# GNN edge stage: the softmax weights and decay factors of `chunk_parts` move from SBUF to PSUM

A Trainium2 kernel in raw Bass, reviewed for correctness before it was run.

## The reference

~~~python
import numpy as np
import jax
import jax.numpy as jnp
def _softmax(x, axis=-1):
    return jax.nn.softmax(x, axis=axis)
def _gelu(x):
    return jax.nn.gelu(x, approximate=True)
def _silu(x):
    return jax.nn.silu(x)
def _sigmoid(x):
    return jax.nn.sigmoid(x)
def _layernorm(x, axis=-1, eps=1e-05):
    m = jnp.mean(x, axis=axis, keepdims=True)
    v = jnp.var(x, axis=axis, keepdims=True)
    return (x - m) / jnp.sqrt(v + eps)
def _scatter_add(tgt, idx, src, axis=0):
    return tgt.at[idx].add(src)
def _segment_sum(src, seg, n):
    return jax.ops.segment_sum(src, seg, n)
kernel_name = 'mk_gps_d1_gnn_r8_913955'
def setup_inputs(seed: int=0):
    np.random.seed(seed)
    _w = jnp.asarray
    def _rec_inputs():
        import jax
        import jax.numpy as jnp
        _gk = jax.random.key(seed)
        x = -0.0003713 + 1 * jax.random.normal(jax.random.fold_in(_gk, 1), (6250, 256), jnp.float32)
        src = jax.random.randint(jax.random.fold_in(_gk, 2), (100000,), 0, 6250, jnp.int32)
        dst = jax.random.randint(jax.random.fold_in(_gk, 3), (100000,), 0, 6250, jnp.int32)
        _o = jnp.argsort(dst, stable=True)
        src = src[_o]
        dst = dst[_o]
        return (x, src, dst)
    x, src, dst = _rec_inputs()
    def _L0_gnn_setup():
        import jax, jax.numpy as jnp
        import numpy as np
        N = 6250
        E = 100000
        DIN = 256
        DOUT = 64
        H = 4
        NEG_SLOPE = 0.01
        key = jax.random.key(seed)
        k0, k1, k2, k3, k4 = jax.random.split(key, 5)
        h = jax.random.normal(k0, (N, DIN), dtype=jnp.float32)
        src = jax.random.randint(k1, (E,), 0, N)
        dst = jax.random.randint(k2, (E,), 0, N)
        W = jax.random.normal(k3, (H, DOUT, DIN), dtype=jnp.float32) * np.float32(np.sqrt(2.0) * np.sqrt(2.0 / (DIN + DOUT)))
        att = jax.random.normal(k4, (H, 2 * DOUT), dtype=jnp.float32) * np.float32(np.sqrt(2.0) * np.sqrt(2.0 / (2 * DOUT + 1)))
        return {'h': h, 'src': src, 'dst': dst, 'W': W, 'att': att}
    _L0_gnn_all = _L0_gnn_setup()
    _L0_gnn_in = {k: v for k, v in _L0_gnn_all.items() if k in ('W', 'att')}
    del _L0_gnn_all
    def _L0_mix_setup():
        import jax, jax.numpy as jnp
        import numpy as np
        HEADS = 8
        DIM_HEAD = 32
        SCALE = DIM_HEAD ** (-0.5)
        EPS = 1e-05
        def _layernorm_gamma(x, gamma):
            mu = jnp.mean(x, axis=-1, keepdims=True)
            var = jnp.var(x, axis=-1, keepdims=True)
            return (x - mu) * jax.lax.rsqrt(var + EPS) * gamma
        key = jax.random.key(seed)
        k1, k2, k3 = jax.random.split(key, 3)
        B, N, D = (8, 2048, 256)
        hidden = HEADS * DIM_HEAD
        x = jax.random.normal(k1, (B, N, D), dtype=jnp.float32)
        Wqkv = jax.random.normal(k2, (D, 3 * hidden), dtype=jnp.float32) * D ** (-0.5)
        Wout = jax.random.normal(k3, (hidden, D), dtype=jnp.float32) * hidden ** (-0.5)
        gamma = jnp.ones((D,), dtype=jnp.float32)
        return {'x': x, 'Wqkv': Wqkv, 'Wout': Wout, 'gamma': gamma}
    _L0_mix_all = _L0_mix_setup()
    _L0_mix_in = {k: v for k, v in _L0_mix_all.items() if k in ('Wqkv', 'Wout', 'gamma')}
    del _L0_mix_all
    def _L0_ffn_setup():
        import jax, jax.numpy as jnp
        import numpy as np
        B, N, D = (16, 512, 256)
        NUM_EXPERTS, TOP_K, HEADS = (4, 2, 4)
        N_EDGES = 131072
        LN_EPS = 1e-05
        def _layernorm(x, g, b):
            mu = x.mean(-1, keepdims=True)
            var = ((x - mu) ** 2).mean(-1, keepdims=True)
            return (x - mu) * jax.lax.rsqrt(var + LN_EPS) * g + b
        def _forward(x, edge_index, W_gat, att_src, att_dst, b_gat, ln_gamma, ln_beta, W1, b1, W2, b2):
            Bc, Nc, Dc = x.shape
            M = Bc * Nc
            x_flat = x.reshape(M, Dc)
            h = (x_flat @ W_gat).reshape(M, HEADS, NUM_EXPERTS)
            loops = jnp.arange(M, dtype=edge_index.dtype)
            src = jnp.concatenate([edge_index[0], loops])
            dst = jnp.concatenate([edge_index[1], loops])
            a_src = (h * att_src).sum(-1)
            a_dst = (h * att_dst).sum(-1)
            e = jax.nn.leaky_relu(a_src[src] + a_dst[dst], negative_slope=0.2)
            e_max = jax.ops.segment_max(e, dst, num_segments=M)
            ee = jnp.exp(e - e_max[dst])
            denom = jax.ops.segment_sum(ee, dst, num_segments=M)
            alpha = ee / (denom[dst] + 1e-16)
            msg = h[src] * alpha[:, :, None]
            agg = jax.ops.segment_sum(msg, dst, num_segments=M).reshape(M, HEADS * NUM_EXPERTS) + b_gat
            scores = _layernorm(agg, ln_gamma, ln_beta).reshape(M, HEADS, NUM_EXPERTS).mean(1)
            scores = scores.reshape(Bc, Nc, NUM_EXPERTS)
            topk_s, topk_i = jax.lax.top_k(scores, TOP_K)
            w = jax.nn.softmax(topk_s, axis=-1)
            out = jnp.zeros_like(x)
            for ei in range(NUM_EXPERTS):
                g = jnp.where(topk_i == ei, w, 0.0).sum(-1)
                hh = jax.nn.gelu(x @ W1[ei] + b1[ei], approximate=False)
                out = out + g[..., None] * (hh @ W2[ei] + b2[ei])
            return out
        key = jax.random.key(seed)
        ks = jax.random.split(key, 8)
        s = 0.05
        return {'x': jax.random.normal(ks[0], (B, N, D), jnp.float32), 'W_gat': jax.random.normal(ks[1], (D, HEADS * NUM_EXPERTS), jnp.float32) * s, 'att_src': jax.random.normal(ks[2], (HEADS, NUM_EXPERTS), jnp.float32) * s, 'att_dst': jax.random.normal(ks[3], (HEADS, NUM_EXPERTS), jnp.float32) * s, 'b_gat': jnp.zeros((HEADS * NUM_EXPERTS,), jnp.float32), 'ln_gamma': jnp.ones((HEADS * NUM_EXPERTS,), jnp.float32), 'ln_beta': jnp.zeros((HEADS * NUM_EXPERTS,), jnp.float32), 'W1': jax.random.normal(ks[4], (NUM_EXPERTS, D, 2 * D), jnp.float32) * s, 'b1': jnp.zeros((NUM_EXPERTS, 2 * D), jnp.float32), 'W2': jax.random.normal(ks[5], (NUM_EXPERTS, 2 * D, D), jnp.float32) * s, 'b2': jnp.zeros((NUM_EXPERTS, D), jnp.float32), 'edge_index': jax.random.randint(ks[6], (2, N_EDGES), 0, B * N, jnp.int32)}
    _L0_ffn_all = _L0_ffn_setup()
    _L0_ffn_in = {k: v for k, v in _L0_ffn_all.items() if k in ('W_gat', 'att_src', 'att_dst', 'b_gat', 'ln_gamma', 'ln_beta', 'W1', 'b1', 'W2', 'b2', 'edge_index')}
    del _L0_ffn_all
    return {'x': x, 'src': src, 'dst': dst, 'L0_gnn_W': _L0_gnn_in['W'], 'L0_gnn_att': _L0_gnn_in['att'], 'L0_mix_Wqkv': _L0_mix_in['Wqkv'], 'L0_mix_Wout': _L0_mix_in['Wout'], 'L0_mix_gamma': _L0_mix_in['gamma'], 'L0_ffn_W_gat': _L0_ffn_in['W_gat'], 'L0_ffn_att_src': _L0_ffn_in['att_src'], 'L0_ffn_att_dst': _L0_ffn_in['att_dst'], 'L0_ffn_b_gat': _L0_ffn_in['b_gat'], 'L0_ffn_ln_gamma': _L0_ffn_in['ln_gamma'], 'L0_ffn_ln_beta': _L0_ffn_in['ln_beta'], 'L0_ffn_W1': _L0_ffn_in['W1'], 'L0_ffn_b1': _L0_ffn_in['b1'], 'L0_ffn_W2': _L0_ffn_in['W2'], 'L0_ffn_b2': _L0_ffn_in['b2'], 'L0_ffn_edge_index': _L0_ffn_in['edge_index']}
def reference(x, src, dst, L0_gnn_W, L0_gnn_att, L0_mix_Wqkv, L0_mix_Wout, L0_mix_gamma, L0_ffn_W_gat, L0_ffn_att_src, L0_ffn_att_dst, L0_ffn_b_gat, L0_ffn_ln_gamma, L0_ffn_ln_beta, L0_ffn_W1, L0_ffn_b1, L0_ffn_W2, L0_ffn_b2, L0_ffn_edge_index):
    import jax
    import jax.numpy as jnp
    def _L0_gnn_ref(h, src, dst, W, att):
        import jax, jax.numpy as jnp
        import numpy as np
        N = 6250
        E = 100000
        DIN = 256
        DOUT = 64
        H = 4
        NEG_SLOPE = 0.01
        z = jnp.einsum('ni,hoi->hno', h, W)
        a_src, a_dst = (att[:, :DOUT], att[:, DOUT:])
        e_src = jnp.einsum('hno,ho->hn', z, a_src)
        e_dst = jnp.einsum('hno,ho->hn', z, a_dst)
        e = e_src[:, src] + e_dst[:, dst]
        e = jnp.where(e > 0, e, NEG_SLOPE * e)
        def per_head(e_h, z_h):
            m = jax.ops.segment_max(e_h, dst, num_segments=N)
            m = jnp.where(jnp.isfinite(m), m, 0.0)
            ex = jnp.exp(e_h - m[dst])
            den = jax.ops.segment_sum(ex, dst, num_segments=N)
            alpha = ex / jnp.maximum(den[dst], jnp.float32(1e-16))
            return jax.ops.segment_sum(alpha[:, None] * z_h[src], dst, num_segments=N)
        out = jax.vmap(per_head)(e, z)
        return jnp.transpose(out, (1, 0, 2)).reshape(N, H * DOUT)
    def _L0_mix_ref(x, Wqkv, Wout, gamma):
        import jax, jax.numpy as jnp
        import numpy as np
        HEADS = 8
        DIM_HEAD = 32
        SCALE = DIM_HEAD ** (-0.5)
        EPS = 1e-05
        def _layernorm_gamma(x, gamma):
            mu = jnp.mean(x, axis=-1, keepdims=True)
            var = jnp.var(x, axis=-1, keepdims=True)
            return (x - mu) * jax.lax.rsqrt(var + EPS) * gamma
        B, N, D = x.shape
        qkv = x @ Wqkv
        q, k, v = jnp.split(qkv, 3, axis=-1)
        def to_heads(t):
            return t.reshape(B, N, HEADS, DIM_HEAD).transpose(0, 2, 1, 3)
        q, k, v = map(to_heads, (q, k, v))
        q = jax.nn.softmax(q, axis=-1) * SCALE
        k = jax.nn.softmax(k, axis=2)
        context = jnp.einsum('bhnd,bhne->bhde', k, v)
        out = jnp.einsum('bhde,bhnd->bhne', context, q)
        out = out.transpose(0, 2, 1, 3).reshape(B, N, HEADS * DIM_HEAD)
        out = out @ Wout
        return _layernorm_gamma(out, gamma)
    def _L0_ffn_ref(x, W_gat, att_src, att_dst, b_gat, ln_gamma, ln_beta, W1, b1, W2, b2, edge_index):
        import jax, jax.numpy as jnp
        import numpy as np
        B, N, D = (16, 512, 256)
        NUM_EXPERTS, TOP_K, HEADS = (4, 2, 4)
        N_EDGES = 131072
        LN_EPS = 1e-05
        def _layernorm(x, g, b):
            mu = x.mean(-1, keepdims=True)
            var = ((x - mu) ** 2).mean(-1, keepdims=True)
            return (x - mu) * jax.lax.rsqrt(var + LN_EPS) * g + b
        def _forward(x, edge_index, W_gat, att_src, att_dst, b_gat, ln_gamma, ln_beta, W1, b1, W2, b2):
            Bc, Nc, Dc = x.shape
            M = Bc * Nc
            x_flat = x.reshape(M, Dc)
            h = (x_flat @ W_gat).reshape(M, HEADS, NUM_EXPERTS)
            loops = jnp.arange(M, dtype=edge_index.dtype)
            src = jnp.concatenate([edge_index[0], loops])
            dst = jnp.concatenate([edge_index[1], loops])
            a_src = (h * att_src).sum(-1)
            a_dst = (h * att_dst).sum(-1)
            e = jax.nn.leaky_relu(a_src[src] + a_dst[dst], negative_slope=0.2)
            e_max = jax.ops.segment_max(e, dst, num_segments=M)
            ee = jnp.exp(e - e_max[dst])
            denom = jax.ops.segment_sum(ee, dst, num_segments=M)
            alpha = ee / (denom[dst] + 1e-16)
            msg = h[src] * alpha[:, :, None]
            agg = jax.ops.segment_sum(msg, dst, num_segments=M).reshape(M, HEADS * NUM_EXPERTS) + b_gat
            scores = _layernorm(agg, ln_gamma, ln_beta).reshape(M, HEADS, NUM_EXPERTS).mean(1)
            scores = scores.reshape(Bc, Nc, NUM_EXPERTS)
            topk_s, topk_i = jax.lax.top_k(scores, TOP_K)
            w = jax.nn.softmax(topk_s, axis=-1)
            out = jnp.zeros_like(x)
            for ei in range(NUM_EXPERTS):
                g = jnp.where(topk_i == ei, w, 0.0).sum(-1)
                hh = jax.nn.gelu(x @ W1[ei] + b1[ei], approximate=False)
                out = out + g[..., None] * (hh @ W2[ei] + b2[ei])
            return out
        return _forward(x, edge_index, W_gat, att_src, att_dst, b_gat, ln_gamma, ln_beta, W1, b1, W2, b2)
    xn = _layernorm(x, axis=-1)
    x = x + _L0_gnn_ref(xn, src, dst, L0_gnn_W, L0_gnn_att) + _L0_mix_ref(xn[None], L0_mix_Wqkv, L0_mix_Wout, L0_mix_gamma)[0]
    x = x + _L0_ffn_ref(_layernorm(x, axis=-1)[None], L0_ffn_W_gat, L0_ffn_att_src, L0_ffn_att_dst, L0_ffn_b_gat, L0_ffn_ln_gamma, L0_ffn_ln_beta, L0_ffn_W1, L0_ffn_b1, L0_ffn_W2, L0_ffn_b2, L0_ffn_edge_index)[0]
    return x
_drawn_inputs = setup_inputs
def setup_inputs(seed=0):
    import zlib
    import numpy as np
    out = dict(_drawn_inputs(seed))
    spreads = {'L0_mix_gamma': (1.0, 0.2),
     'L0_ffn_b_gat': (0.0, 0.1),
     'L0_ffn_ln_gamma': (1.0, 0.2),
     'L0_ffn_ln_beta': (0.0, 0.1),
     'L0_ffn_b1': (0.0, 0.1),
     'L0_ffn_b2': (0.0, 0.1)}
    factors = {}
    for name, (base, spread) in spreads.items():
        noise = np.random.default_rng([zlib.crc32(name.encode()), seed]).standard_normal(out[name].shape)
        drawn = base * np.exp(spread * noise) if base else spread * noise
        out[name] = jnp.asarray(drawn.astype(out[name].dtype))
    for name, factor in factors.items():
        out[name] = (out[name] * factor).astype(out[name].dtype)
    return out
~~~

## The kernel before

This version passed the check below.

Parts that the change does not touch are left out, as marked.

~~~python
from contextlib import ExitStack
import concourse.bass as bass
from concourse import mybir
P = 128
N = 6250
NT = (N + P - 1) // P
NPAD = NT * P
LAST = N - (NT - 1) * P
D = 256
H = 4
EPS = 1e-5
NEG = -1.0e30
NOWHERE = 1 << 20
HIS = 64
MIX_HEADS, MIX_DIM = 8, 32
EXPERTS, HIDDEN = 4, 512
FFN_BLOCK = 7
Y_SLOTS = 3
F32 = mybir.dt.float32
BF16 = mybir.dt.bfloat16
FP16 = mybir.dt.float16
I32 = mybir.dt.int32
ALU = mybir.AluOpType
ACT = mybir.ActivationFunctionType
AX = mybir.AxisListType.X
# ... lines 26 to 33 left out
GNN = Graph("gnn", 100000, 784, 14, 256, 0.01)
FFN = Graph("ffn", 131072, 1024, 16, 16, 0.2)
ROW_BITS, PART_BITS = 10, 7
assert FFN.width == 1 << ROW_BITS and P == 1 << PART_BITS
DST_MAX, KEY_DST, KEY_SRC, KEY_BIAS = (1 << 13) - 1, 17, 4, 1 << 11
# ... lines 39 to 48 left out
def in_two_stages(eng, count, front, back):
    def step(t, i, s):
        front(t, i, s)
        if not first(t):
            back(t - 1, i - 1 if s == 0 else i, 1 - s)
    in_pairs(eng, count, step)
    back(count - 1, (count - 1) // 2, (count - 1) % 2)
def tile_rows(t):
    return LAST if isinstance(t, int) and t == NT - 1 else P
def heads(ap, per_head):
    return ap.unsqueeze(2).to_broadcast([P, H, per_head])
class Kernel:
# ... lines 61 to 65 left out
    def sb(self, stack, name, shape, dt=F32):
        return stack.enter_context(self.nc.sbuf_tensor(f"{self.part}_{name}", list(shape), dt))
    def several(self, stack, name, *shapes):
        sizes = [1] * len(shapes)
        for n, shape in enumerate(shapes):
# ... lines 71 to 82 left out
    def ps(self, stack, name, shape, dt=F32):
        return stack.enter_context(self.nc.psum_tensor(f"{self.part}_{name}", list(shape), dt))
    def sem(self, stack, name):
        sem = self.nc.alloc_semaphore(f"{self.part}_{name}")
# ... lines 87 to 94 left out
    def dram(self, name, shape, dt=F32):
        t = self.nc.dram_tensor(name, list(shape), dt, kind="Internal").ap()
        self.scratch[name] = t
        return t
    def setup(self):
# ... lines 100 to 102 left out
        self.below = self.sb(keep, "below", [P, P])
        self.start_rows = {g.name: self.sb(keep, f"start_rows_{g.name}", [P, NT, 1 + H]) for g in (GNN, FFN)}
        self.ed = {name: rows[:, :, 1:1 + H] for name, rows in self.start_rows.items()}
        self.seg_at = {g.name: self.sb(keep, f"seg_at_{g.name}", [P, NT + 1], I32) for g in (GNN, FFN)}
        self.end_at = {g.name: self.sb(keep, f"end_at_{g.name}", [P, NT + 7], I32) for g in (GNN, FFN)}
        self.carry_at = {g.name: self.sb(keep, f"carry_at_{g.name}", [P, NT + 7], I32) for g in (GNN, FFN)}
        self.counts = {g.name: self.sb(keep, f"counts_{g.name}", [P, HIS]) for g in (GNN, FFN)}
        self.edge_src = {g.name: self.sb(keep, f"src_{g.name}", [P, g.width + 2 * g.chunk], I32)
                         for g in (GNN, FFN)}
        self.row_dram = {"gnn": self.dram("gnn_rows", [NPAD, GNN.row]), "ffn": self.dram("ffn_rows", [NPAD, FFN.row])}
        self.qkv_dram = self.dram("qkv", [NPAD, 3 * D])
        self.seg_dram = {g.name: self.dram(f"seg_{g.name}", [P * g.width, 1 + H]) for g in (GNN, FFN)}
        self.state_dram = {g.name: self.dram(f"state_{g.name}", [P * g.width, g.state]) for g in (GNN, FFN)}
        self.carry_dram = {g.name: self.dram(f"carry_{g.name}", [P, g.state]) for g in (GNN, FFN)}
        self.kmax = self.sb(keep, "kmax", [P, D])
        ident, ones, below = self.ident, self.ones, self.below
        with ExitStack() as here:
# ... lines 120 to 130 left out
            def _(dve):
                for g in (GNN, FFN):
                    dve.memset(self.edge_src[g.name][:, :], 0)
                    dve.memset(self.start_rows[g.name][:, :, 0:1], 1.0)
                    dve.memset(self.end_at[g.name][:, NT:NT + 7], NOWHERE)
                    dve.memset(self.carry_at[g.name][:, NT:NT + 7], NOWHERE)
    def load_x(self, stack):
        nc, x = self.nc, self.io["x"]
        self.X = self.sb(stack, "X", [P, NT, D])
        X = self.X
        widest = max(g.width for g in (GNN, FFN)) * (1 + H)
        with ExitStack() as here:
            nothing = self.sb(here, "nothing", [P, widest])
# ... lines 144 to 150 left out
            def _(sp):
# ... lines 152 to 154 left out
                sp.wait_ge(zeroed, 1)
                for g in (GNN, FFN):
                    sp.dma_start(self.seg_dram[g.name].rearrange("(p w) c -> p (w c)", w=g.width),
                                 nothing[:, 0:g.width * (1 + H)]).then_inc(starts_out, 16)
                sp.wait_ge(loaded, 32)
                sp.wait_ge(starts_out, 32)
    def counting_parts(self, g, dst, stack):
        W = g.width
        U = 16
        full = g.edges // W
        padding = g.edges != P * W
        loads = 4 if padding else 1
        dst_i = self.sb(stack, "dst_i", [P, W], I32)
        part_i = self.sb(stack, "part_i", [P, W], I32)
# ... lines 169 to 171 left out
        oh_lo, oh_hi = self.sb(stack, "oh_lo", [P, 2, U, P], BF16), self.sb(stack, "oh_hi", [P, 2, U, HIS], BF16)
        hist = self.ps(stack, "hist", [P, 512])
        names = ("padded", "dst_loaded", "iota_made", "hot", "counted")
        padded, loaded, iota_made, hot, counted = (self.sem(stack, n) for n in names)
        class Steps:
            groups = W // U
            def sp_load(sp):
                if padding:
# ... lines 180 to 185 left out
                    sp.dma_start(dst_i[full:full + 1, 0:g.edges - full * W],
                                 dst[full * W:g.edges].rearrange("(p w) -> p w", p=1)).then_inc(loaded, 16)
                else:
                    sp.dma_start(dst_i[:, :], dst.rearrange("(p w) -> p w", w=W)).then_inc(loaded, 16)
            def sp_end(sp):
# ... lines 191 to 227 left out
    def segments(self, g):
        nc = self.nc
        W = g.width
        cnt = self.counts[g.name]
        with ExitStack() as here:
            (tot, run, base, nz, end, t1, t2, q1, q2) = self.several(
                here, "nodes_small",
                [P, HIS],
# ... lines 236 to 243 left out
            qi = self.sb(here, "qi", [P, NT], I32)
            pre, total = self.ps(here, "pre", [P, HIS]), self.ps(here, "total", [P, HIS])
            prefixed = self.sem(here, "prefixed")
            block = here.enter_context(nc.Block())
# ... lines 248 to 301 left out
    def norm_stats(self, stack):
# ... lines 303 to 305 left out
        with ExitStack() as here:
            (mv, st, mv7, eps, std) = self.several(
                here, "stat_parts",
                [P, NT, 2],
# ... lines 310 to 335 left out
    def project(self):
# ... lines 337 to 339 left out
        with ExitStack() as here:
# ... lines 341 to 344 left out
            wqkv = self.sb(here, "wqkv", [P, 2, 3 * D])
            (xn, xt) = self.several(
                here, "turned_rows",
                [P, 2, D],
                [P, 2, 2, P])
            (z_row, qkv, km) = self.several(
                here, "kmax_parts",
                [P, 2, D + 2 * H],
# ... lines 353 to 355 left out
            kdiag = self.sb(here, "kdiag", [P, 2, P])
            tp = self.ps(here, "tp", [P, 2, 512])
            pz, pqk = self.ps(here, "pz", [P, 2, 512]), self.ps(here, "pqk", [P, 2, 512])
            pv = self.ps(here, "pv", [P, 512])
            count = self.counting_parts(GNN, io["dst"], here)
            assert count.groups == NT
            names = ("att_clear", "w_loaded", "w_turned", "w_ready", "xn_ready", "turned", "xt_ready", "projected",
# ... lines 363 to 369 left out
            def _(sp):
# ... lines 371 to 382 left out
                def store(t, i, s):
                    sp.wait_ge(z_evac, t + 1)
                    sp.dma_start(self.row_dram["gnn"][bass.ds(t * P, P), :], z_row[:, s, 0:GNN.row]).then_inc(z_out[s], 16)
                    sp.wait_ge(qk_evac, t + 1)
                    sp.dma_start(self.qkv_dram[bass.ds(t * P, P), :], qkv[:, s, :]).then_inc(qkv_out[s], 16)
# ... lines 388 to 494 left out
    def mix(self):
        nc, io = self.nc, self.io
        ident, ones, kmax = self.ident, self.ones, self.kmax
        SCALE = MIX_DIM ** -0.5
        G = 7
        groups = NT // G
        assert groups * G == NT
        COUNTS = 4
        with ExitStack() as here:
            out = self.sb(here, "mix_out", [P, NT, D])
            count = self.counting_parts(FFN, io["L0_ffn_edge_index"][1, :], here)
            assert count.groups == COUNTS * (2 * groups + 2)
            (loaded, made, wout, gamma, bmask, ctx, rden, cw, qt, mx, sm, st, mv, mv7, std, eps) = self.several(
                here, "mix_parts",
                [P, 2, G * 2 * D],
# ... lines 510 to 523 left out
                [P, 1])
            pc = [self.ps(here, f"pc{j}", [P, 512]) for j in range(2)]
            pt, pm = self.ps(here, "pt", [P, 2, 512]), self.ps(here, "pm", [P, 2, 512])
            pd = [pt[:, j, 0:1] for j in range(2)]
            names = ("w_loaded", "shifted", "k_exp", "summed", "ctx_ready", "cw_made", "cw_ready", "q_shifted", "q_exp",
# ... lines 529 to 542 left out
            def some_counts(counting, eng, n):
                for v in range(COUNTS):
                    early = isinstance(n, int) and n + v < 2
                    counting(eng, n + v, 0 if early else 1, v % 2)
            def row(tensor, t):
                return tensor[:, bass.ds(t, 1), :].rearrange("p a d -> p (a d)")
            @block.sync
            def _(sp):
# ... lines 551 to 559 left out
                def load_q(g, i, s):
                    if first(i):
                        sp.wait_ge(summed, groups - (groups - 1 + s) % 2)
                    else:
                        sp.wait_ge(q_shifted, g - 1)
                    sp.dma_start(tiles(loaded[:, :, 0:G * D], s), self.qkv_dram[rows_of(g), 0:D]
# ... lines 566 to 575 left out
            def _(pool):
                count.pool_iota(pool)
                self.scatter_starts(GNN, pool, starts_out, lambda t: None)
            @block.tensor
            def _(pe):
                def context(g, i, s):
                    pe.wait_ge(k_exp, g + 1)
                    for u in range(G):
                        head = first(g) and u == 0
                        tail = isinstance(g, int) and g == groups - 1 and u == G - 1
                        rows = LAST if tail else P
                        for j in range(2):
                            cols = slice(j * P, (j + 1) * P)
# ... lines 589 to 597 left out
                for j in range(2):
                    mm = pe.matmul(pm[:, j, 0:D], ctx[:, j, :], wout[:, j, :], start=True, stop=True)
                mm.then_inc(cw_made, 1)
                pe.wait_ge(cw_ready, 1)
                some_counts(count.pe_count, pe, groups * COUNTS)
                def rows_out(g, i, s):
# ... lines 604 to 610 left out
                    for u in range(G):
# ... lines 612 to 617 left out
                        for j in range(2):
                            mm = pe.matmul(pm[:, slot, 0:D], qt[:, slot, j * P:(j + 1) * P], cw[:, j, :],
                                           start=(j == 0), stop=(j == 1))
                        mm.then_inc(mixed, 1)
# ... lines 622 to 626 left out
            def _(act):
# ... lines 628 to 631 left out
                def copies(g, s):
                    for u in range(G):
# ... lines 634 to 638 left out
                        act.wait_ge(mixed, t + 1)
                        act.activation(row(out, t), pm[:, slot, 0:D], ACT.Copy).then_inc(mix_evac, 1)
                def step(g, i, s):
                    act.wait_ge(q_shifted, g + 1)
# ... lines 643 to 650 left out
            def _(dve):
# ... lines 652 to 674 left out
                for j in range(2):
                    ins = dve.tensor_scalar(cw[:, j, :], pm[:, j, 0:D], rden[:, j:j + 1], SCALE, ALU.mult, ALU.mult)
                ins.then_inc(cw_ready, 1)
                def by_head(ap):
# ... lines 679 to 737 left out
    def sort_edges(self):
        nc, io = self.nc, self.io
        W, HALF = FFN.width, FFN.width // 2
# ... lines 741 to 743 left out
        with ExitStack() as here:
# ... lines 745 to 747 left out
            odd, turn = self.sb(here, "odd", [P, 2]), self.sb(here, "turn", [P, PART_BITS])
            tp = self.ps(here, "tp", [P, 2, HALF])
            placed, loaded, ready, turned, back = (self.sem(here, n) for n in ("placed", "loaded", "ready", "turned", "back"))
            block = here.enter_context(nc.Block())
            turns = 2 * (top - ROW_BITS)
            def row_stride(bit):
                return 4 << bit if bit < ROW_BITS - 2 else 1 << (bit - (ROW_BITS - 2))
            def half(h):
                return slice(h * HALF, (h + 1) * HALF)
# ... lines 757 to 788 left out
            def _(dve):
# ... lines 790 to 839 left out
                for k in range(ROW_BITS + 1, top + 1):
# ... lines 841 to 849 left out
                    for bit in bits_here:
                        if bit == bits_here[0] or bit == 0:
                            for h in range(2):
# ... lines 853 to 855 left out
                                if bit == 0:
                                    ins.then_inc(ready, 1)
                        else:
                            compare(now, slice(0, W), 1 << bit)
                        dve.drain()
# ... lines 861 to 863 left out
                    for bit in range(ROW_BITS - 1, -1, -1):
# ... lines 865 to 868 left out
                        elif bit > 0 or k == top:
                            compare(now, slice(0, W), row_stride(bit))
                        else:
                            break
                        dve.drain()
                        now = 1 - now
                by_place = self.edge_src["ffn"][:, 0:W].rearrange("p (h l) -> p l h", h=4)
                dve.tensor_scalar(by_place, keys[now][:, :].bitcast(I32).rearrange("p (l h) -> p l h", h=4), KEY_SRC, DST_MAX,
                                  ALU.logical_shift_right, ALU.bitwise_and)
    def scatter_starts(self, g, pool, scattered, ready):
        bound = pool.to_reg(P * g.width - 1)
        for t in range(NT):
            ready(t)
            pool.indirect_dma_start(
                out=self.seg_dram[g.name][:, :],
                out_offset=bass.IndirectOffsetOnAxis(ap=self.seg_at[g.name][:, t:t + 1], axis=0),
                in_=self.start_rows[g.name][:, t, :], in_offset=None, bounds_check=bound, oob_is_err=False) \
                .then_inc(scattered, 16)
        pool.wait_ge(scattered, 16 * NT)
    def starts(self, g, stack):
        nc = self.nc
        W = g.width
        ident, ones = self.ident, self.ones
        seg_dram = self.seg_dram[g.name]
        neg = self.sb(stack, "neg", [P, W])
        ed = self.sb(stack, "ed_edge", [P, H, W])
        whole, whole_neg = self.sb(stack, "whole", [P, 1]), self.sb(stack, "whole_neg", [P, 1])
        diag = self.sb(stack, "diag", [P, P])
        whole_row = self.sb(stack, "whole_row", [H, P])
        self.neg, self.ed_edge, self.whole_neg = neg, ed, whole_neg
        with ExitStack() as mine:
            (seg, same, last, chain, carry_in, lastt) = self.several(
                mine, "start_parts",
                [P, W, 1 + H],
                [P, W],
                [P, H],
                [H, P + 1],
                [P, H],
                [H, P])
            pa, pb = self.ps(mine, "pa", [P, P]), self.ps(mine, "pb", [P, P])
            names = ("seg_loaded", "last_ready", "spread", "chained", "turned")
            seg_loaded, last_ready, spread, chained, turned = (self.sem(mine, n) for n in names)
            block = mine.enter_context(nc.Block())
            @block.sync
            def _(sp):
                sp.dma_start(seg[:, :, :].rearrange("p w c -> p (w c)"), seg_dram.rearrange("(p w) c -> p (w c)", w=W)) \
                  .then_inc(seg_loaded, 16)
                sp.wait_ge(seg_loaded, 16)
            @block.vector
            def _(dve):
                dve.wait_ge(seg_loaded, 16)
                dve.tensor_scalar(neg[:, :], seg[:, :, 0], NEG, None, ALU.mult)
                dve.tensor_scalar(same[:, :], seg[:, :, 0], -1.0, 1.0, ALU.mult, ALU.add)
                dve.tensor_reduce(whole[:, :], seg[:, :, 0], AX, ALU.max)
                dve.drain()
                dve.tensor_scalar(whole[:, :], whole[:, :], -1.0, 1.0, ALU.mult, ALU.add)
                for h in range(H):
                    dve.tensor_tensor_scan(ed[:, h, :], same[:, :], seg[:, :, 1 + h], 0.0, ALU.mult, ALU.add)
                dve.drain()
                dve.tensor_copy(last[:, :], ed[:, :, W - 1])
                dve.tensor_scalar(whole_neg[:, :], whole[:, :], -NEG, NEG, ALU.mult, ALU.add)
                dve.tensor_scalar(diag[:, :], ident[:, :], whole[:, 0:1], None, ALU.mult)
                dve.drain()
                dve.sem_inc(last_ready, 1)
                dve.wait_ge(spread, 1)
                dve.tensor_copy(whole_row[:, :], pb[0:H, :])
                dve.tensor_copy(lastt[:, :], pa[0:H, :])
                dve.memset(chain[:, 0:1], 0.0)
                dve.drain()
                dve.tensor_tensor_scan(chain[:, 1:P + 1], whole_row[:, :], lastt[:, :], 0.0, ALU.mult, ALU.add).then_inc(chained, 1)
                dve.wait_ge(turned, 1)
                dve.tensor_copy(carry_in[:, :], pa[:, 0:H])
                dve.drain()
                for h in range(H):
                    dve.tensor_tensor_scan(ed[:, h, :], same[:, :], seg[:, :, 1 + h], carry_in[:, h:h + 1], ALU.mult, ALU.add)
            @block.tensor
            def _(pe):
                pe.wait_ge(last_ready, 1)
                pe.transpose(pa[0:H, :], last[:, :], ident[:, :])
                pe.matmul(pb[0:H, :], ones[:, 0:H], diag[:, :], start=True, stop=True).then_inc(spread, 1)
                pe.wait_ge(chained, 1)
                pe.transpose(pa[:, 0:H], chain[:, 0:P], ident[0:H, 0:H]).then_inc(turned, 1)
    def chunk_parts(self, g, stack, fin, finm):
        W, T, C, R, S, K = g.width, g.chunk, g.cols, g.row, g.state, g.per_head
        neg, ed, src = self.neg, self.ed_edge, self.edge_src[g.name]
        idx = self.sb(stack, "idx", [P, 2, T], I32)
        (e, m, dl, pm, w, r) = self.several(
            stack, "chunk_parts",
            [P, H, T],
            [P, 2, H, T + 1],
            [P, H, T + 1],
            [P, H, T],
            [P, H, T],
            [P, C + H, T + 1])
        got = self.sb(stack, "got", [P, 2, T, R])
        y = self.sb(stack, "y", [P, 2, C + H, T + 1])
        rows = self.sb(stack, "rows", [P, 2, T, S])
        names = ("idx_ready", "gather_begun", "logits_ready", "w_ready", "r_ready", "scanned", "rows_ready")
        idx_ready, gather_begun, logits_ready, w_ready, r_ready, scanned, rows_ready = (self.sem(stack, n) for n in names)
        gathered = [self.sem(stack, f"gathered{s}") for s in range(2)]
        stored = [self.sem(stack, f"stored{s}") for s in range(2)]
        by_part = self.state_dram[g.name].rearrange("(p w) s -> p w s", w=W)
        class Steps:
            def pool_gather(pool, bound, c, s):
                pool.wait_ge(idx_ready, c + 1)
                pool.sem_inc(gather_begun, 1)
                for t in range(T):
                    pool.indirect_dma_start(
                        out=got[:, s, t, :], out_offset=None, in_=self.row_dram[g.name][:, :],
                        in_offset=bass.IndirectOffsetOnAxis(ap=idx[:, s, t:t + 1], axis=0),
                        bounds_check=bound, oob_is_err=False).then_inc(gathered[s], 16)
            def dve_start(dve):
                for s in range(2):
                    dve.tensor_copy(idx[:, s, :], src[:, s * T:(s + 1) * T]).then_inc(idx_ready, 1)
                dve.memset(m[:, 1, :, T:T + 1], NEG)
                dve.memset(dl[:, :, 0:1], NEG)
                dve.memset(y[:, 1, :, T:T + 1], 0.0)
                dve.drain()
            def dve_logits(dve, c, i, s):
                at = bass.ds(c * T, T)
                neg_h = neg[:, at].unsqueeze(1).to_broadcast([P, H, T])
                dve.wait_ge(gathered[s], i * (16 * T) + 16 * T)
                dve.tensor_tensor(e[:, :, :], got[:, s, :, C:C + H].rearrange("p t h -> p h t"), ed[:, :, at], ALU.add)
                if not first(i):
                    dve.wait_ge(rows_ready, c - 1)
                dve.tensor_copy(m[:, s, :, 0:1], m[:, 1 - s, :, T:T + 1])
                dve.drain()
                dve.scalar_tensor_tensor(e[:, :, :], e[:, :, :], g.slope, e[:, :, :], ALU.mult, ALU.max)
                dve.drain()
                for h in range(H):
                    dve.tensor_tensor_scan(m[:, s, h, 1:T + 1], neg[:, at], e[:, h, :], m[:, s, h, 0:1], ALU.add, ALU.max)
                dve.drain()
                dve.tensor_tensor(pm[:, :, :], e[:, :, :], m[:, s, :, 1:T + 1], ALU.subtract)
                dve.tensor_tensor(dl[:, :, 1:T + 1], m[:, s, :, 0:T], neg_h, ALU.add)
                dve.drain()
                dve.tensor_tensor(dl[:, :, 1:T + 1], dl[:, :, 1:T + 1], m[:, s, :, 1:T + 1], ALU.subtract) \
                   .then_inc(logits_ready, 1)
                dve.tensor_copy(y[:, s, :, 0:1], y[:, 1 - s, :, T:T + 1])
            def act_exps(act, c):
                act.wait_ge(logits_ready, c + 1)
                act.activation(w[:, :, :], pm[:, :, :], ACT.Exp).then_inc(w_ready, 1)
                if not (isinstance(c, int) and c == 0):
                    act.wait_ge(scanned, c)
                for h in range(H):
                    act.activation(r[:, h * K:(h + 1) * K, :], dl[:, h, :].unsqueeze(1).to_broadcast([P, K, T + 1]), ACT.Exp)
                act.activation(r[:, C:C + H, :], dl[:, :, :], ACT.Exp).then_inc(r_ready, 1)
            def dve_weigh(dve, c, s):
                dve.wait_ge(w_ready, c + 1)
                for h in range(H):
                    dve.tensor_tensor(y[:, s, h * K:(h + 1) * K, 1:T + 1],
                                      got[:, s, :, h * K:(h + 1) * K].rearrange("p t k -> p k t"),
                                      w[:, h, :].unsqueeze(1).to_broadcast([P, K, T]), ALU.mult)
                dve.tensor_copy(y[:, s, C:C + H, 1:T + 1], w[:, :, :])
                dve.drain()
                dve.tensor_copy(idx[:, s, :], src[:, bass.ds((c + 2) * T, T)]).then_inc(idx_ready, 1)
            def dve_scan(dve, c, s):
                dve.wait_ge(r_ready, c + 1)
                flat = y[:, s, :, :].rearrange("p c t -> p (c t)")
                dve.tensor_tensor_scan(flat, r[:, :, :].rearrange("p c t -> p (c t)"), flat, 0.0, ALU.mult, ALU.add) \
                   .then_inc(scanned, 1)
                dve.drain()
            def act_rows(act, c, i, s):
                act.wait_ge(scanned, c + 1)
                if not first(i):
                    act.wait_ge(stored[s], i * 16)
                act.activation(rows[:, s, :, 0:C + H].rearrange("p t c -> p c t"), y[:, s, :, 1:T + 1], ACT.Copy)
                act.activation(rows[:, s, :, C + H:S].rearrange("p t h -> p h t"), m[:, s, :, 1:T + 1], ACT.Copy) \
                   .then_inc(rows_ready, 1)
            def sp_store(sp, c, s):
                sp.wait_ge(rows_ready, c + 1)
                sp.dma_start(by_part[:, bass.ds(c * T, T), :], rows[:, s, :, :]).then_inc(stored[s], 16)
            def sp_end(sp):
                for s in range(2):
                    sp.wait_ge(stored[s], 16 * (g.chunks // 2))
# ... lines 1043 to 1046 left out
    def carry(self, g, fin, finm):
        nc = self.nc
        C, S, K = g.cols, g.state, g.per_head
        ident, ones, whole_neg, carry_dram = self.ident, self.ones, self.whole_neg, self.carry_dram[g.name]
        with ExitStack() as mine:
            groups = [(a, min(a + P, C)) for a in range(0, C, P)] + [(C, C + H)]
            (mt, ms, wn_row, f0, f1, f1c, diag2, spread_w, acc, keep_row, run, table) = self.several(
                mine, "carry_parts",
                [H, P],
# ... lines 1056 to 1065 left out
                [P, S])
            pa, pb, pc = (self.ps(mine, n, [P, 512]) for n in ("pa", "pb", "pc"))
            names = ("sel_made", "diag_ready", "spread", "max_ready", "f_ready", "f_turned", "fin_ready", "fin_turned", "run_ready",
                     "run_turned", "table_ready", "table_out")
            sel_made, diag_ready, spread, max_ready, f_ready, f_turned, fin_ready, fin_turned, run_ready, run_turned, table_ready, table_out = \
                (self.sem(mine, n) for n in names)
            block = mine.enter_context(nc.Block())
# ... lines 1073 to 1084 left out
            def _(pe):
                pe.wait_ge(diag_ready, 1)
                pe.transpose(pa[0:H, 0:P], finm[:, :], ident[:, :])
                pe.matmul(pb[0:H, 0:P], ones[:, 0:H], diag2[:, :], start=True, stop=True).then_inc(spread, 1)
                pe.wait_ge(max_ready, 1)
                pe.transpose(pc[:, 0:H], ms[:, 0:P], ident[0:H, 0:H])
# ... lines 1091 to 1104 left out
            def _(dve):
                dve.tensor_scalar(diag2[:, :], ident[:, :], whole_neg[:, 0:1], None, ALU.mult).then_inc(diag_ready, 1)
                dve.memset(ms[:, 0:1], NEG)
                dve.memset(run[:, :, 0:1], 0.0)
                dve.wait_ge(spread, 1)
                dve.tensor_copy(wn_row[:, :], pb[0:H, 0:P])
                dve.tensor_copy(mt[:, :], pa[0:H, 0:P])
# ... lines 1112 to 1145 left out
    def gnn_edges(self, fin, finm):
        with ExitStack() as here:
            edge = self.chunk_parts(GNN, here, fin, finm)
            block = here.enter_context(self.nc.Block())
            @block.gpsimd
            def _(pool):
                bound = pool.to_reg(NPAD - 1)
                in_pairs(pool, GNN.chunks, lambda c, i, s: edge.pool_gather(pool, bound, c, s))
            @block.sync
            def _(sp):
                in_pairs(sp, GNN.chunks, lambda c, i, s: edge.sp_store(sp, c, s))
                edge.sp_end(sp)
            @block.scalar
            def _(act):
                def step(c, i, s):
                    edge.act_exps(act, c)
                    edge.act_rows(act, c, i, s)
                in_pairs(act, GNN.chunks, step)
            @block.vector
            def _(dve):
                edge.dve_start(dve)
                def step(c, i, s):
                    edge.dve_logits(dve, c, i, s)
                    edge.dve_weigh(dve, c, s)
                    edge.dve_scan(dve, c, s)
                in_pairs(dve, GNN.chunks, step)
                edge.dve_end(dve)
    def ffn_and_experts(self, fin, finm, xt_all):
        nc, io = self.nc, self.io
        FT = HIDDEN // P
        B = FFN_BLOCK
        HALF = B * P // 2
        blocks = NT // B
        EH = FT * 2
        pairs = FFN.chunks // 2
        assert blocks * EXPERTS <= pairs
        with ExitStack() as here:
# ... lines 1183 to 1186 left out
            yrow = self.sb(here, "yrow", [P, B, D])
            ph, po = self.ps(here, "ph", [P, 4, 512]), self.ps(here, "po", [P, 4, 512])
            names = ("w_loaded", "hid_made", "hid_ready", "out_made", "out_used")
            w_loaded, hid_made, hid_ready, out_made, out_used = (self.sem(here, n) for n in names)
# ... lines 1191 to 1196 left out
            def walk(eng, step, rest):
# ... lines 1198 to 1200 left out
                for e in range(1, EXPERTS):
                    with eng.Fori(0, blocks) as b:
                        step(b, e, b + e * blocks)
                if rest is not None:
                    with eng.Fori(blocks * EXPERTS, pairs) as i:
                        rest(i)
# ... lines 1207 to 1231 left out
            def _(pe):
                pe.wait_ge(w_loaded, 16 * EXPERTS * (3 + FT))
                def step(b, e, q):
# ... lines 1235 to 1245 left out
                    for t in range(B):
# ... lines 1247 to 1249 left out
                        elif not begun(q, e):
                            pe.wait_ge(out_used, q * B + (t + 5 - B if t + 4 < B else t + 1 - B))
                        for f in range(FT):
                            mm = pe.matmul(po[:, slot, 0:D], hid[:, f, t * P:(t + 1) * P], w2[:, e, f, :],
# ... lines 1254 to 1315 left out
    def combine(self, gate, out):
        nc = self.nc
        B = FFN_BLOCK
        blocks = NT // B
        x, y = self.fin_x, self.fin_y
        with ExitStack() as here:
# ... lines 1322 to 1329 left out
            def _(act):
                for b in range(blocks):
                    act.wait_ge(ready, b + 1)
                    a, full = b * B, (B if b < blocks - 1 else B - 1)
                    act.dma_start(out[a * P:(a + full) * P, :].rearrange("(t p) d -> p t d", p=P), x[:, a:a + full, :]) \
                       .then_inc(stored, 16)
# ... lines 1336 to 1350 left out
    def gather_nodes(self, g, own=None, agg=None, early=None):
        nc = self.nc
        C, S, K = g.cols, g.state, g.per_head
        G = 7
        groups = NT // G
        assert groups * G == NT
        parts = 2 if own is None else 3
        with ExitStack() as here:
            idx = self.sb(here, "idx", [P, 2, 2, G], I32)
            st = self.sb(here, "st", [P, 2, G, 2, S])
            d = self.sb(here, "d", [P, 2, 3, G, H])
            (mstar, ya, yb, den, den2) = self.several(
                here, "node_parts",
                [P, G, H],
# ... lines 1365 to 1371 left out
            block = here.enter_context(nc.Block())
            if early is not None:
                @block.sync
                def _(sp):
# ... lines 1376 to 1396 left out
            def _(dve):
# ... lines 1398 to 1408 left out
                def step(q, i, s):
# ... lines 1410 to 1414 left out
                    dve.drain()
                    if own is not None:
                        own_m = own[1][:, at, :]
                        dve.tensor_tensor(mstar[:, :, :], mstar[:, :, :], own_m, ALU.max)
# ... lines 1419 to 1434 left out
                    dve.drain()
                    if own is not None:
                        dve.tensor_tensor(by_head(yb[:, :, :]), by_head(own[0][:, at, :]), over_head(d[:, s, 2, :, :]), ALU.mult)
                        dve.tensor_tensor(den[:, :, :], den[:, :, :], d[:, s, 2, :, :], ALU.add)
                        dve.drain()
                        dve.tensor_tensor(ya[:, :, :], ya[:, :, :], yb[:, :, :], ALU.add)
                        dve.tensor_scalar(den[:, :, :], den[:, :, :], 1e-16, None, ALU.add)
                    else:
                        dve.tensor_scalar(den[:, :, :], den[:, :, :], 1e-16, None, ALU.max)
                    dve.drain()
                    dve.reciprocal(den[:, :, :], den[:, :, :])
                    dve.drain()
                    if own is None:
                        dve.tensor_tensor(by_head(ya[:, :, :]), by_head(ya[:, :, :]), over_head(den[:, :, :]), ALU.mult)
                        dve.drain()
                        dve.tensor_tensor(self.X[:, at, :], self.X[:, at, :], ya[:, :, :], ALU.add)
                    else:
                        dve.tensor_tensor(by_head(agg[:, at, :]), by_head(ya[:, :, :]), over_head(den[:, :, :]), ALU.mult)
                in_pairs(dve, groups, step)
    def project_ffn(self, own_h, own_m, xt_all):
        nc, io = self.nc, self.io
        C = FFN.cols
        ident = self.ident
        with ExitStack() as here:
# ... lines 1459 to 1461 left out
            wt = self.sb(here, "w_turned_sb", [C, 2, P])
            (xn, xt, rows, own) = self.several(
                here, "row_parts",
                [P, 2, D],
                [P, 2, 2, P],
                [P, 2, C + 2 * H],
                [P, NT, H])
            tp, pz, pw = self.ps(here, "tp", [P, 2, 512]), self.ps(here, "pz", [P, 2, 512]), self.ps(here, "pw", [P, 512])
            names = ("att_clear", "w_loaded", "w_turned", "wt_ready", "w_made", "w_ready", "xn_ready", "turned", "xt_ready",
                     "projected", "evac", "starts_out", "x_stored")
# ... lines 1472 to 1562 left out
    def route(self, agg, gate):
        nc, io = self.nc, self.io
        C = FFN.cols
        with ExitStack() as here:
            (par, y, sq, mean, var, std, eps, sc, rank, cmp, tops, is_top, ex, ws) = self.several(
                here, "route_parts",
                [P, 3, C],
# ... lines 1570 to 1649 left out
    def run(self, out):
        def begin(part):
            self.part = part
        with self.keep:
# ... lines 1654 to 1656 left out
            with ExitStack() as with_x:
# ... lines 1658 to 1660 left out
                begin("segments_gnn")
                self.segments(GNN)
                begin("mix")
                self.mix()
            begin("segments_ffn")
            self.segments(FFN)
            with ExitStack() as mine:
                begin("sort")
                self.sort_edges()
                begin("starts_gnn")
                self.starts(GNN, mine)
                fin, finm = self.several(mine, "last_states", [P, GNN.cols + H], [P, H])
                begin("stage1")
                self.gnn_edges(fin, finm)
                begin("carry_gnn")
                self.carry(GNN, fin, finm)
            with ExitStack() as later:
                own_h, own_m, agg, gate = self.several(
                    later, "by_node",
                    [P, NT, FFN.cols],
# ... lines 1681 to 1684 left out
                with ExitStack() as with_xt:
                    xt_all = self.sb(with_xt, "xt_all", [P, 2, NPAD])
                    with ExitStack() as with_x:
                        begin("x_again")
                        self.reload_x(with_x)
                        begin("nodes_gnn")
                        self.gather_nodes(GNN)
                        begin("project_ffn")
                        self.project_ffn(own_h, own_m, xt_all)
                    with ExitStack() as mine:
                        begin("starts_ffn")
                        self.starts(FFN, mine)
                        fin, finm = self.several(mine, "last_states", [P, FFN.cols + H], [P, H])
                        begin("stage2")
                        self.ffn_and_experts(fin, finm, xt_all)
# ... lines 1700 to 1710 left out
_INS = ['x', 'src', 'dst', 'L0_gnn_W', 'L0_gnn_att', 'L0_mix_Wqkv', 'L0_mix_Wout', 'L0_mix_gamma', 'L0_ffn_W_gat',
        'L0_ffn_att_src', 'L0_ffn_att_dst', 'L0_ffn_b_gat', 'L0_ffn_ln_gamma', 'L0_ffn_ln_beta', 'L0_ffn_W1',
        'L0_ffn_b1', 'L0_ffn_W2', 'L0_ffn_b2', 'L0_ffn_edge_index']
def kernel(**inputs):
# ... lines 1715 to 1720 left out
    for name in _INS:
        a = _np.ascontiguousarray(inputs[name])
        arrays[f"in_{name}_dram"] = a
        io[name] = nc.dram_tensor(f"in_{name}_dram", a.shape, _mybir.dt.from_np(a.dtype), kind="ExternalInput").ap()
    out = nc.dram_tensor("out_0_dram", (N, D), _mybir.dt.float32, kind="ExternalOutput").ap()
# ... lines 1726 to 1729 left out
~~~

## The change

In the GNN edge stage no matmul runs, so all of PSUM is free. The change puts the two products of the ScalarE exponentials there: the decay factors `r` and the edge weights `w`, both as views of one `[P, 4096]` tensor. ScalarE then writes to the memory it sits closer to, and about 15.5 KiB per partition of SBUF is released. The FFN stage, whose experts fill PSUM with `ph` and `po`, keeps both buffers in SBUF.

~~~diff
--- before.py
+++ after.py
@@ -951,16 +951,23 @@
     def chunk_parts(self, g, stack, fin, finm):
         W, T, C, R, S, K = g.width, g.chunk, g.cols, g.row, g.state, g.per_head
         neg, ed, src = self.neg, self.ed_edge, self.edge_src[g.name]
         idx = self.sb(stack, "idx", [P, 2, T], I32)
-        (e, m, dl, pm, w, r) = self.several(
+        (e, m, dl, pm) = self.several(
             stack, "chunk_parts",
             [P, H, T],
             [P, 2, H, T + 1],
             [P, H, T + 1],
-            [P, H, T],
-            [P, H, T],
-            [P, C + H, T + 1])
+            [P, H, T])
+        if g is GNN:
+            spread, decays = self.ps(stack, "factors", [P, 4096]), (C + H) * (T + 1)
+            r = spread[:, 0:decays].rearrange("p (c t) -> p c t", t=T + 1)
+            w = spread[:, decays:decays + H * T].rearrange("p (h t) -> p h t", t=T)
+        else:
+            w, r = self.several(
+                stack, "factors",
+                [P, H, T],
+                [P, C + H, T + 1])
         got = self.sb(stack, "got", [P, 2, T, R])
         y = self.sb(stack, "y", [P, 2, C + H, T + 1])
         rows = self.sb(stack, "rows", [P, 2, T, S])
         names = ("idx_ready", "gather_begun", "logits_ready", "w_ready", "r_ready", "scanned", "rows_ready")
~~~

## The check

The check is the build for the chip, then a run in the instruction-level simulator with its race detector on. The run must end, and the outputs must be finite and agree with the reference within bounds. The ways it can end:

A. it passes
B. a data race: two accesses to the same memory (SBUF, PSUM or DRAM) that nothing orders, a PSUM bank conflict among them
C. a semaphore race: a wait that different increments can meet, or an increment or clear that is not ordered with a wait and can change what the wait sees
D. deadlock or hang: instructions wait on each other for ever, whether the build finds the cycle, the simulator stops, or the run times out
E. NaN or inf turns up in an output or on the way
F. wrong values: finite, but they differ from the reference by more than the check allows
G. a read of memory that was never written or still holds another tile's data, or an access out of bounds
H. the build refuses the kernel: no space, an operand or instruction that the hardware rules do not allow, or a check of the builder such as low-precision accumulation
I. the chip stops the program with an error

## The review, before the run

**Space.** For GNN, C=256, H=4, T=14. `decays = (C + H) * (T + 1)` is 260·15 = 3900 and `w` takes 4·14 = 56, so the last used column is 3955 of 4096. The tensor takes all eight banks. The PSUM tensors of `starts` sit in its inner `mine` stack and are released before `gnn_edges`. `project` shows 2+2+2+1+1 = 8 banks and `ffn_and_experts` shows 4+4, so no PSUM tensor can be held in `keep`. The space fits.

**Layout.** `r` is a contiguous `(c t)` view, so `r[:, :, :].rearrange("p c t -> p (c t)")` still merges. `w[:, h, :].unsqueeze(1).to_broadcast([P, K, T])` is the same form as before. The FFN branch gets the same shapes in SBUF.

**Operand rules.** The weigh `tensor_tensor` takes `got` (SBUF) and `w` (PSUM), and the scan takes `r` (PSUM) and `flat` (SBUF). Each has one PSUM tensor input. Writes are fp32. GpSimd and the DMAs touch only `got`, `idx` and `rows`. Operands that cross banks are a small doubt for the build.

**Semaphores.** None changes. Per chunk, `logits_ready`, `w_ready`, `r_ready`, `scanned` and `rows_ready` each still rise by one.

**Reuse by address.**
- `w` of chunk c+1 is written after `logits_ready` reaches c+2. DVE raises that after its weigh and scan of chunk c, each closed by a drain.
- `r` of chunk c is written after `act.wait_ge(scanned, c)`, so after the scan of chunk c-1.
- The scan reads `r` after `r_ready`, which sits on the last ScalarE write of `r`.
- No two accesses to the same words are left unordered.

**Reuse by bank.** This deserves the least trust. Between two engines, PSUM has to be ordered per 2 KiB bank and 32-partition quadrant, not per address. The Trainium skill's PSUM page says that ScalarE and VectorE on one bank and quadrant collide even on disjoint columns.

Banks are 512 fp32 wide:

| Access | Columns | Banks |
|---|---|---|
| `r`, head 0 | 0–959 | 0–1 |
| `r`, head 1 | 960–1919 | 1–3 |
| `r`, head 2 | 1920–2879 | 3–5 |
| `r`, head 3 | 2880–3839 | 5–7 |
| `r[:, C:C + H, :]` | 3840–3899 | 7 |
| `w` | 3900–3955 | 7 |

So `w` shares bank 7 with the end of `r`, on all 128 partitions.

ScalarE runs `act.activation(w[:, :, :], pm[:, :, :], ACT.Exp).then_inc(w_ready, 1)` and goes straight on to `r`. Its only wait, on `scanned` ≥ c, is already met, and chunk 0 has no wait. VectorE, released by the same `w_ready`, reads `w` in four `tensor_tensor` calls and in `dve.tensor_copy(y[:, s, C:C + H, 1:T + 1], w[:, :, :])`. Nothing makes ScalarE's head-3 and tail writes wait for those reads. `dve.wait_ge(r_ready, c + 1)` comes only after them.

Timing does not separate them either. A ScalarE head of 960 elements takes about 0.8 µs plus a fixed 0.15–0.2 µs, so bank 7 is written about 3.4–4.2 µs after `w_ready`. A VectorE head of 896 elements takes about 1.06 µs, so head 3 reads `w` from about 3.2 to 4.2 µs, and the copy follows. The windows overlap in the first chunk and in each later one.

In SBUF the same schedule was legal because the addresses are disjoint. No spare bank exists, since `r` needs 7.6 of the eight. A cure would keep `w` in SBUF, or make ScalarE wait for the weigh before it enters bank 7.

**Numerics and initial contents.** The values are the same fp32 results. Every column of `r` and `w` that is read is written first in its chunk. `dl[:, :, 0:1]` is NEG, whose exponential is 0. No new NaN source appears.

**What could save it.** It passes if the race detector compares PSUM accesses by address only, or checks only TensorE against the others.

A 0.17, B 0.70, C 0.01, D 0.01, E 0.01, F 0.02, G 0.02, H 0.05, I 0.01

Forecast: B

## The result

The version failed with a data race.

~~~text
PsumBankConflict: PSUM bank conflict (core 0): DVE READ(stage1_factors) and the earlier Activation WRITE(stage1_factors) both use PSUM bank 7, partitions 0-31, and nothing orders them: the earlier instruction is Activation instruction #348 and engine DVE is only synchronized with Activation instructions through #343. Two engines may not access one 2048-byte PSUM bank within the same 32-partition quadrant at the same time, reads included and whether or not their bytes overlap (here partitions 0-127 on Activation and 0-127 on DVE): the bank is one single-ported RAM per partition and the hardware does not arbitrate. On trn2 the NEFF runs to completion and NRT reports TRAINIUM_NC_ERROR_TYPE_PSUM_COLLISION (NRT_EXEC_COMPLETED_WITH_ERR, code 1004), a colliding read can return corrupted data and a colliding Activation or DVE write is mostly dropped; measured for every pairing of a PE write, an Activation read or write and a DVE read or write in one block, clean across quadrants and across banks. Order the two with a semaphore wait, or put them on different banks. (neuron-cc's scheduler fences such pairs, in a pass concourse does not run; Tile serializes the accesses to each PSUM bank.)
Prior Instruction I-4728 : ACT Activation out=[dt.float32@stage1_factors_set+3840:[[4096, 128], [1, 60]]] in=[dt.float32@stage1_chunk_parts_set+176:[[292, 128], [1, 60]], 0, 1, 0] func=ActivationFunctionType.Exp  update:S[stage1_r_ready]++1
Current Instruction I-4807 : DVE TensorTensor wait:S[stage1_w_ready]>=1 out=[dt.float32@stage1_y_set+1:[[7800, 128], [15, 64], [1, 14]]] in=[dt.float32@stage1_got_set:[[7280, 128], [1, 64], [260, 14]], dt.float32@stage1_factors_set+3900:[[4096, 128], [0, 64], [1, 14]]] op=AluOpType.mult 
~~~

## The repair

A later version passed the same check. Against the failing version:

~~~diff
--- before.py
+++ after.py
@@ -953,26 +953,27 @@
         neg, ed, src = self.neg, self.ed_edge, self.edge_src[g.name]
         idx = self.sb(stack, "idx", [P, 2, T], I32)
         (e, m, dl, pm) = self.several(
             stack, "chunk_parts",
             [P, H, T],
             [P, 2, H, T + 1],
             [P, H, T + 1],
             [P, H, T])
         if g is GNN:
-            spread, decays = self.ps(stack, "factors", [P, 4096]), (C + H) * (T + 1)
-            r = spread[:, 0:decays].rearrange("p (c t) -> p c t", t=T + 1)
-            w = spread[:, decays:decays + H * T].rearrange("p (h t) -> p h t", t=T)
+            spread, outer = self.ps(stack, "spread", [P, 4096]), 3 * K
+            r_parts = [spread[:, 0:outer * (T + 1)].rearrange("p (c t) -> p c t", t=T + 1),
+                       self.sb(stack, "decays", [P, C + H - outer, T + 1])[:, :, :]]
+            w = spread[:, 3072:3072 + H * T].rearrange("p (h t) -> p h t", t=T)
         else:
-            w, r = self.several(
-                stack, "factors",
-                [P, H, T],
-                [P, C + H, T + 1])
+            (w,) = self.several(stack, "weights", [P, H, T])
+            outer, r_parts = C + H, [self.sb(stack, "decays", [P, C + H, T + 1])[:, :, :]]
+        def decay(a, b):
+            return r_parts[0][:, a:b, :] if b <= outer else r_parts[1][:, a - outer:b - outer, :]
         got = self.sb(stack, "got", [P, 2, T, R])
         y = self.sb(stack, "y", [P, 2, C + H, T + 1])
         rows = self.sb(stack, "rows", [P, 2, T, S])
         names = ("idx_ready", "gather_begun", "logits_ready", "w_ready", "r_ready", "scanned", "rows_ready")
         idx_ready, gather_begun, logits_ready, w_ready, r_ready, scanned, rows_ready = (self.sem(stack, n) for n in names)
         gathered = [self.sem(stack, f"gathered{s}") for s in range(2)]
         stored = [self.sem(stack, f"stored{s}") for s in range(2)]
         by_part = self.state_dram[g.name].rearrange("(p w) s -> p w s", w=W)
         class Steps:
@@ -1011,34 +1012,38 @@
                 dve.tensor_tensor(dl[:, :, 1:T + 1], dl[:, :, 1:T + 1], m[:, s, :, 1:T + 1], ALU.subtract) \
                    .then_inc(logits_ready, 1)
                 dve.tensor_copy(y[:, s, :, 0:1], y[:, 1 - s, :, T:T + 1])
             def act_exps(act, c):
                 act.wait_ge(logits_ready, c + 1)
                 act.activation(w[:, :, :], pm[:, :, :], ACT.Exp).then_inc(w_ready, 1)
                 if not (isinstance(c, int) and c == 0):
                     act.wait_ge(scanned, c)
                 for h in range(H):
-                    act.activation(r[:, h * K:(h + 1) * K, :], dl[:, h, :].unsqueeze(1).to_broadcast([P, K, T + 1]), ACT.Exp)
-                act.activation(r[:, C:C + H, :], dl[:, :, :], ACT.Exp).then_inc(r_ready, 1)
+                    act.activation(decay(h * K, (h + 1) * K), dl[:, h, :].unsqueeze(1).to_broadcast([P, K, T + 1]), ACT.Exp)
+                act.activation(decay(C, C + H), dl[:, :, :], ACT.Exp).then_inc(r_ready, 1)
             def dve_weigh(dve, c, s):
                 dve.wait_ge(w_ready, c + 1)
                 for h in range(H):
                     dve.tensor_tensor(y[:, s, h * K:(h + 1) * K, 1:T + 1],
                                       got[:, s, :, h * K:(h + 1) * K].rearrange("p t k -> p k t"),
                                       w[:, h, :].unsqueeze(1).to_broadcast([P, K, T]), ALU.mult)
                 dve.tensor_copy(y[:, s, C:C + H, 1:T + 1], w[:, :, :])
                 dve.drain()
                 dve.tensor_copy(idx[:, s, :], src[:, bass.ds((c + 2) * T, T)]).then_inc(idx_ready, 1)
             def dve_scan(dve, c, s):
                 dve.wait_ge(r_ready, c + 1)
-                flat = y[:, s, :, :].rearrange("p c t -> p (c t)")
-                dve.tensor_tensor_scan(flat, r[:, :, :].rearrange("p c t -> p (c t)"), flat, 0.0, ALU.mult, ALU.add) \
-                   .then_inc(scanned, 1)
+                flat, at = y[:, s, :, :].rearrange("p c t -> p (c t)"), 0
+                for part in r_parts:
+                    r = part.rearrange("p c t -> p (c t)")
+                    some = flat[:, at:at + r.shape[1]]
+                    ins = dve.tensor_tensor_scan(some, r, some, 0.0, ALU.mult, ALU.add)
+                    at += r.shape[1]
+                ins.then_inc(scanned, 1)
                 dve.drain()
             def act_rows(act, c, i, s):
                 act.wait_ge(scanned, c + 1)
                 if not first(i):
                     act.wait_ge(stored[s], i * 16)
                 act.activation(rows[:, s, :, 0:C + H].rearrange("p t c -> p c t"), y[:, s, :, 1:T + 1], ACT.Copy)
                 act.activation(rows[:, s, :, C + H:S].rearrange("p t h -> p h t"), m[:, s, :, 1:T + 1], ACT.Copy) \
                    .then_inc(rows_ready, 1)
             def sp_store(sp, c, s):
~~~

## Why

**The fault.** `chunk_parts` cuts two buffers with different handshakes out of one PSUM tensor, and both have a piece in one bank. For GNN, `decays` is (256 + 4)·15 = 3900. So `r` takes columns 0–3899 and `w = spread[:, decays:decays + H * T]` takes 3900–3955. A bank holds 512 fp32 columns, so bank 7 starts at column 3584. It holds the end of `r` for head 3 (3584–3839), the tail `r[:, C:C + H, :]` (3840–3899) and all of `w`.

**The order of events, chunk 0.**
- ScalarE writes `w` and raises `w_ready`.
- With c = 0 it skips the `scanned` wait, writes four heads of `r`, then the tail, and raises `r_ready`.
- VectorE passes `dve.wait_ge(w_ready, c + 1)` and reads `w`. It waits for `r_ready` only later, in `dve_scan`.

So the wait before the reads covers the `w` write and nothing after it.

**The message matches this.** The prior write is at `stage1_factors_set+3840` with 60 columns, which is the tail. The current read is at `+3900` with `wait:S[stage1_w_ready]>=1`, which is head 0 of `w` in chunk 0. VectorE is "only synchronized with Activation instructions through #343" and the write is #348. Five ScalarE writes of `r`, four heads and the tail, follow the `w` write, so #343 fits the `w` write. The bytes are disjoint, and the check goes by bank.

Later chunks have the same gap. The wait on `scanned` ≥ c repeats what `act_rows` of chunk c-1 already waited for, and it says nothing about the weigh of chunk c.

**What removes it.**
- `outer = 3 * K` = 192 leaves three heads of `r` in PSUM: 192·15 = 2880 columns, banks 0–5.
- The other 68 rows, head 3 and the tail, go to the SBUF tensor `decays`.
- `w = spread[:, 3072:3072 + H * T]` starts at 6·512, so `w` has bank 6 to itself. Bank 7 is unused.

Each bank now holds at most one buffer, and the existing waits order it. For `w`, VectorE reads after `w_ready`, and ScalarE rewrites after the next `logits_ready`, which follows the weigh. For banks 0–5, the scan reads after `r_ready`, and ScalarE rewrites after `scanned`. This cures the conflict: the shared bank is gone and the later version passed.

**Lines that follow from the split.** `decay(a, b)` picks the piece: heads 0–2 end at or below 192, and head 3 and the tail go to the second piece. The scan becomes two, each started from 0.0. That gives the same result, because `dl[:, :, 0:1]` is NEG, so the first decay of every row is 0 and each row restarts. `scanned` is raised once, on the second scan, so its count per chunk is unchanged.

**Lines with nothing to do with the fault.** The FFN branch stays in SBUF with one piece and one scan. The renaming of `factors` to `spread`, `weights` and `decays` changes nothing here.

**Not settled.** The message calls the tail write the earlier access, although VectorE could have begun head 0 while ScalarE was still on the heads. Whether that is simulated time or the detector's processing order is not shown. Nor is it shown whether other conflicts would have been reported after this first one; in the code the head-3 write of `r` in bank 7 is unordered with the reads of `w` too.

## On a chip

Yes, it can do harm: the Trainium skill's PSUM page reports that ScalarE and VectorE overlapping in time on one bank and quadrant raise `PSUM_COLLISION` (status 1004) even at disjoint columns, that colliding reads mostly return wrong data, and that a write colliding only with a read, as here, landed intact. So the values that VectorE reads from `w` are the ones at risk. Nothing orders the two here, and by the review's timing estimate ScalarE's head-3 and tail writes fall while VectorE is still reading `w`. This kernel was not run on a chip.

## The review in hindsight

The forecast was right. The deciding step was to turn the column ranges into banks and see that "`w` shares bank 7 with the end of `r`". It then asked which wait stands between ScalarE's later writes and VectorE's reads, and found that `r_ready` "comes only after them".

After the missing wait the review added durations, to show that the windows also overlap at head 3 of the weigh. The tool instead reported the tail write against the head-0 read, a pair which that timeline keeps about three microseconds apart. The check asks whether anything orders the pair, so the missing wait was enough for the forecast; the timing bears on what a chip would do.

One flaw is real. The review wrote "No spare bank exists, since `r` needs 7.6 of the eight" and offered only moving `w` to SBUF or adding a wait. It took for granted that `r` must stay whole. The repair moved 68 of the 260 rows of `r` to SBUF, which freed banks 6 and 7. The line `dve.memset(dl[:, :, 0:1], NEG)` shows that every row restarts, so the scan could be cut at any row.

## What to carry to other kernels

When buffers move from SBUF to PSUM, redo the ordering argument per 2 KiB bank and 32-partition quadrant, because a schedule that was safe through disjoint addresses need not be safe there. Divide the column ranges, counted from a bank's start, by 512 fp32, list what lives in each bank, and for each bank and quadrant find a wait or an all-engine barrier between every access of one engine and every access of another, reads included. Check that buffers with different semaphores have no bank in common, counting the bank in which each one ends, unless waits or barriers order the engines' accesses to that bank; if they do not fit that way, one cure is to cut one where its computation restarts and leave the rest in SBUF.
